# A change to a kernel

A Trainium2 kernel in raw Bass. Each change is traced through the code before it is run; then its result is given, and at the end why.

## The inputs

The reference program's inputs, by name, type and shape:

~~~text
L0_attn_x: float32 [4, 512, 128]
L0_attn_w_qkv: float32 [384, 128]
L0_attn_b_qkv: float32 [384]
L0_attn_w_out: float32 [128, 128]
L0_attn_b_out: float32 [128]
L0_ffn_Wg: float32 [128, 8]
L0_ffn_W1: float32 [8, 128, 256]
L0_ffn_b1: float32 [8, 256]
L0_ffn_W2: float32 [8, 256, 128]
L0_ffn_b2: float32 [8, 128]
L0_c: float32 [4, 128]
L0_wmod: float32 [128, 768]
L1_attn_Wq: float32 [128, 128]
L1_attn_Wk: float32 [128, 128]
L1_attn_Wv: float32 [128, 128]
L1_attn_Wo: float32 [128, 128]
L1_attn_bo: float32 [128]
L1_attn_betas: float32 [1, 4, 1, 1]
L1_attn_mem: float32 [4, 32, 32]
L1_attn_z: float32 [4, 32, 1]
L1_ffn_Wqkv: float32 [6, 128, 3072]
L1_ffn_q_scale: float32 [6, 64]
L1_ffn_k_scale: float32 [6, 64]
L1_ffn_Wo: float32 [6, 1024, 128]
L1_ffn_ln_g: float32 [6, 128]
L1_ffn_ln_b: float32 [6, 128]
L1_ffn_W1: float32 [6, 128, 682]
L1_ffn_b1: float32 [6, 682]
L1_ffn_W2: float32 [6, 341, 128]
L1_ffn_b2: float32 [6, 128]
L1_c: float32 [4, 128]
L1_wmod: float32 [128, 768]
~~~

## The kernel

This version passes the check below. Parts that the changes do not touch are left out, as marked.

~~~python
import math
from contextlib import ExitStack
import numpy as np
import concourse.bass as bass
from concourse import mybir
F32 = mybir.dt.float32
F32R = mybir.dt.float32r
BF16 = mybir.dt.bfloat16
ALU = mybir.AluOpType
ACT = mybir.ActivationFunctionType
AX = mybir.AxisListType
P = 128
B = 4
S = 512
T = S // P
EPS = 1e-5
BIG = -1e30
# ... lines 18 to 20 left out
DEPTH, HL, DL, WIN = 6, 16, 64, 32
INNER = HL * DL
PAIRS = HL // 2
DI = int(P * 4 * 2 / 3)
CH = [(0, P), (P, P), (2 * P, DI - 2 * P)]
FFC = len(CH)
GW = 32
G = P // GW
# ... lines 29 to 31 left out
def shape_constants():
# ... lines 33 to 36 left out
    alibi = np.where(d <= 0, d, BIG).astype(f)
    causal = np.where(d <= 0, 0.0, BIG).astype(f)
# ... lines 39 to 42 left out
    first = ok & ~((p[:, None] < WIN) & (j < WIN))
    wmask = np.stack([np.where(ok, 0.0, BIG), np.where(first, 0.0, BIG)], 1).astype(f)
    half = np.arange(0, DL, 2, dtype=f)
# ... lines 46 to 50 left out
    power = (t - S // 2) / f(WIN // 2)
# ... lines 52 to 63 left out
class Chain:
    def __init__(self, eng, sem, base=0):
        self.eng, self.sem, self.base, self.n = eng, sem, base, 0
# ... lines 67 to 69 left out
    def mark(self, ins):
        ins.then_inc(self.sem, 1)
        self.n += 1
    def settle(self):
        self.eng.wait_ge(self.sem, self.base + self.n)
DVE_A = 64
def build(nc, ins, out):
    ctx = ExitStack()
# ... lines 78 to 89 stand in the diff
        rot = sb("rot", [P, 4, T, DL])
        rev = sb("rev", [P, T, NE])
# ... lines 92 to 100 left out
        cw = sb("cw", [P, 3, 2, B])
        modT = sb("modT", [P, B, NMOD])
        gsgn = sb("gsgn", [P, B, NMOD])
        gneg = sb("gneg", [P, B, NMOD])
# ... lines 105 to 111 stand in the diff
        qks = sb("qks", [P, 2, DEPTH, DL])
        lcol = sb("lcol", [P, DEPTH, 9])
        lcur = sb("lcur", [P, 9])
        rtab = sb("rtab", [P, 4, T, DL])
# ... lines 116 to 128 stand in the diff
        Qm = nc.alloc_sbuf_tensor_at("Qm", [P, 2, S], F32R, offset=slab_at + 8 * G * S)
        ARENA = 27504
        arena = sb("arena", [P, ARENA])
        class Area:
            def __init__(self):
                self.at = 0
# ... lines 135 to 169 left out
        wmod = setup.take(2, 6 * P)
        rt = a.take(12, T * NE)
# ... lines 172 to 178 stand in the diff
        ss = a.take(2, 2 * HL).rearrange("p k (h u) -> p k h u", u=2)
        rr = a.take(2, HL)
        Vt = a.take(T, INNER)
        qT = a.take(PAIRS, P)
        kT = a.take(PAIRS, WIN + S)
# ... lines 184 to 191 left out
        fa = a.take(FFC, S)
        V2 = slab[:, 0:G * INNER].rearrange("p (b w f) -> p b w f", b=2, w=G)
        On = slab[:, G * INNER:(G + 1) * INNER]
        pj = ctx.enter_context(nc.psum_tensor("pj", [P, 2, S], F32))
        tr = ctx.enter_context(nc.psum_tensor("tr", [P, 2, S], F32))
        sc = ctx.enter_context(nc.psum_tensor("sc", [P, 2, S], F32))
        oo = ctx.enter_context(nc.psum_tensor("oo", [P, 2, S], F32))
# ... lines 199 to 204 left out
        ld_q, ld_k, ld_v, ld_wo, ld_ff = sem("ld_q"), sem("ld_k"), sem("ld_v"), sem("ld_wo"), sem("ld_ff")
        st_out = sem("st_out")
        dve_c, pool_c = sem("dve_c"), sem("pool_c")
        zeroed, passed = sem("zeroed"), sem("passed")
# ... lines 209 to 225 left out
        lg_mm, lg_sub, lg_exp, routed, s_tr, s_ev = (
            sem("lg_mm"), sem("lg_sub"), sem("lg_exp"), sem("routed"), sem("s_tr"), sem("s_ev"))
# ... lines 228 to 234 stand in the diff
            sem("qk_tr"), sem("qk_cp"), sem("sc_mm"), sem("t_sub"), sem("e_exp"), sem("ri_ok"))
        e_tr, on_ok, on_tr = sem("e_tr"), sem("on_ok"), sem("on_tr")
        v2_in = (sem("v2_even"), sem("v2_odd"))
        pt_cp, o_mm, o_cp, wo_mm, y_att, xs_f = (
            sem("pt_cp"), sem("o_mm"), sem("o_cp"), sem("wo_mm"), sem("y_att"), sem("xs_f"))
        w1_mm, gelu_ev, ff_ev, w2_mm, y_ff = (
            sem("w1_mm"), sem("gelu_ev"), sem("ff_ev"), sem("w2_mm"), sem("y_ff"))
        lnb_in, lnb_var, lnb_rstd, lnb_norm, lnb_back, lnb_out = (
            sem("lnb_in"), sem("lnb_var"), sem("lnb_rstd"), sem("lnb_norm"), sem("lnb_back"), sem("lnb_out"))
        wmask_ok = sem("wmask_ok")
        lc_ok = sem("lc_ok")
# ... lines 246 to 250 left out
        LNB = (lnb_in, lnb_var, lnb_rstd, lnb_norm, lnb_back, lnb_out, lnb_bn, lnb_ag)
        LNA_BANKS = [(tr[:, 0], tr[:, 1]) if i in (0, 7) else (sc[:, 1], oo[:, 1]) if i in (3, 4)
# ... lines 253 to 258 stand in the diff
                eng.wait_ge(s_, v_)
        def apart(eng):
            eng.sem_inc(passed, 1)
        block = ctx.enter_context(nc.Block())
        N_CONST = []
# ... lines 264 to 288 stand in the diff
                sp.dma_start(dst, src, allow_slow_non_contiguous=True).then_inc((ld_const, ld_late)[late], 16)
                N_CONST.append(late)
            load(ident[:, :], ins["ident"])
# ... lines 292 to 299 left out
            sp.wait_ge(zeroed, 1)
            for j in range(2):
                for c in range(3):
                    load(bst[c * GW:(c + 1) * GW, 0, j, :],
                         ins["L0_attn_b_qkv"][j * P:(j + 1) * P].rearrange("(g r) -> r g", g=G))
            load(bv[:, :], ins["L0_attn_b_qkv"][2 * P:3 * P].partition_broadcast(P))
# ... lines 306 to 312 stand in the diff
                sp.dma_start(xtok, x_v[bass.ds(b, 1)].rearrange("a p t k -> (a p) t k")).then_inc(ld_x, 16)
            load_x(0)
            load(wg[:, :], ins["L0_ffn_Wg"], 1)
            load(mw1, ins["L0_ffn_W1"].rearrange("e k h -> k e h"), 1)
            load(mw2, ins["L0_ffn_W2"].rearrange("e (c k) n -> k e c n", c=2), 1)
            for c in range(2):
                load(mb1[:, :, c], ins["L0_ffn_b1"][:, c * P:(c + 1) * P].rearrange("e k -> k e"), 1)
# ... lines 320 to 326 stand in the diff
                load(memz[h * D1:(h + 1) * D1, P + h:P + h + 1], ins["L1_attn_z"][h], 1)
            load(wmask[:, :, :], ins["wmask"], 1)
            load(rot[:, :, :, :], ins["rot"], 1)
# ... lines 330 to 333 left out
            for k, (o, n) in enumerate(CH):
                for part_ in range(2):
                    load(lcol[0:n, :, 3 + 3 * part_ + k],
                         ins["L1_ffn_b1"][:, part_ * DI + o:part_ * DI + o + n].rearrange("l k -> k l"), 1)
# ... lines 338 to 350 stand in the diff
                sp.dma_start(wo[:, :, :], w_v[bass.ds(l, 1)].rearrange("a k p n -> (a k) p n")
                             ).then_inc(ld_wo, 16)
            def ff_weights(l):
                wait(sp, w2_mm, l * B)
                apart(sp)
                sp.dma_start(w1[:, :], ins["L1_ffn_W1"][bass.ds(l, 1)].rearrange("a k n -> (a k) n")
                             ).then_inc(ld_ff, 16)
                for k, (o, n) in enumerate(CH):
                    sp.dma_start(w2[0:n, k, :],
                                 ins["L1_ffn_W2"][bass.ds(l, 1), o:o + n, :].rearrange("a k n -> (a k) n")
                                 ).then_inc(ld_ff, 16)
            def windows(g, t):
                sp.wait_ge(v_cp, g * 2 + 2)
                apart(sp)
                wait(sp, o_mm, g - 1)
                apart(sp)
                for u in range(2):
                    f = slice(u * S, (u + 1) * S)
                    for w in range(1, G):
                        sp.dma_start(V2[u * DL:(u + 1) * DL, t % 2, w, :],
                                     Vt[(w - 1) * WIN:(w + 1) * WIN, t, f]).then_inc(v2_in[t % 2], 16)
                    sp.dma_start(V2[u * DL + WIN:(u + 1) * DL, t % 2, 0, :], Vt[0:WIN, t, f]
                                 ).then_inc(v2_in[t % 2], 16)
                    if t > 0:
# ... lines 375 to 391 stand in the diff
            run_slots(sp, slot)
            out_v = out.rearrange("b (t p) k -> b p t k", p=P)
            with sp.Fori(0, B) as b:
                sp.wait_ge(f_cp, b + 1)
                sp.dma_start(out_v[bass.ds(b, 1)].rearrange("a p t k -> (a p) t k"), xn[:, :, :]
                             ).then_inc(st_out, 16)
            sp.wait_ge(st_out, 16 * B)
# ... lines 399 to 404 left out
        def _(pe):
            def mm(o, l, r, start=True, stop=True, **k):
                return nc.tensor.matmul(o, l, r, start=start, stop=stop, **k)
            def tp(o, i):
                return nc.tensor.transpose(o, i, ident[0:i.shape[0], 0:i.shape[0]])
            def norm_in(sems, bank, src):
                for t in range(T):
                    last = tp(bank[:, t * P:(t + 1) * P], src[:, t * P:(t + 1) * P])
                last.then_inc(sems[0], 1)
            def norm_back(sems, bank, k):
                pe.wait_ge(sems[3], k + 1)
                for t in range(T):
                    last = tp(bank[:, t * P:(t + 1) * P], xn[:, t, :])
                last.then_inc(sems[4], 1)
# ... lines 419 to 579 left out
            def project(g, t, c):
                if c < 2:
# ... lines 582 to 588 stand in the diff
                    pr = 4 * (j % 2) + u
                    last = tp(tr[:, j % 2, u * P:(u + 1) * P], ra[:, t % 2, j // 2, pr * P:(pr + 1) * P])
# ... lines 591 to 596 left out
            def turn_out(g, j):
                pe.wait_ge(on_ok, g + 1)
# ... lines 599 to 602 left out
            def window_scores(g, t, u):
                pe.wait_ge(qk_cp, g * 4 + 4)
                wait(pe, t_sub, g)
# ... lines 606 to 616 left out
            def values(n, g, t):
# ... lines 618 to 620 left out
                wait(pe, on_ok, g)
# ... lines 622 to 630 left out
            def ff_up(m, k):
                o, w = CH[k]
# ... lines 633 to 651 stand in the diff
                    for j in range(2):
                        if c_:
                            pe.wait_ge(qk_cp, g * 4 - 4 + j + 1)
                        else:
                            pe.wait_ge(o_cp, g * 2 - 6 + j + 1)
                        turn_probs(g - 2, j)
                def turn_q():
                    for j in range(2):
                        if isinstance(g, int) and g == 2:
                            pe.wait_ge(qk_cp, 2 + j + 1)
                        wait(pe, o_cp, g * 2 - 6 + j + 1)
                        turn(g - 1, t - 1, j)
                def turn_k():
                    for j in range(2):
                        if d_:
                            pe.wait_ge(pt_cp, g * 2 - 4 + j + 1)
                        else:
                            pe.wait_ge(qk_cp, g * 4 - 4 + j + 1)
                        turn(g - 1, t - 1, 2 + j)
                def out_():
                    for j in range(2):
                        if c_:
# ... lines 674 to 752 stand in the diff
            with pe.Fori(0, B) as b:
                pe.wait_ge(x_fin, b + 1)
# ... lines 755 to 759 left out
        def _(ve):
            v = nc.vector
            def ln_stats(sems, bank, k):
                ve.wait_ge(sems[0], k + 1)
                for t in range(T):
                    last = v.bn_stats(stats[:, t, :], bank[:, t * P:(t + 1) * P])
                last.then_inc(sems[6], 1)
                ve.wait_ge(sems[6], k + 1)
                apart(ve)
                for t in range(T):
                    last = v.bn_aggr(mv[:, t, :], stats[:, t, :])
                last.then_inc(sems[7], 1)
                ve.wait_ge(sems[7], k + 1)
                v.tensor_scalar(rstd[:, :], mv[:, :, 1], EPS, None, ALU.add).then_inc(sems[1], 1)
            def ln_apply(sems, bank, k):
                ve.wait_ge(sems[2], k + 1)
                for t in range(T):
                    last = v.tensor_scalar(xn[:, t, :], bank[:, t * P:(t + 1) * P], mv[:, t, 0:1],
                                           rstd[:, t:t + 1], ALU.subtract, ALU.mult)
                last.then_inc(sems[3], 1)
# ... lines 780 to 1012 left out
            def clamp(g, k):
                ve.wait_ge(ss_ok, g * 4 + 2 * k + 2)
                wait(ve, qk_rdy, g * 2 - 2 + k + 1)
                apart(ve)
                v.tensor_reduce(rr[:, k, :], ss[:, k, :, :], AX.X, ALU.max).then_inc(r_ok, 1)
            def soft1(g):
# ... lines 1019 to 1022 left out
                v.tensor_tensor(Tm.rearrange("p (a u) b -> p u a b", u=2),
                                sc[:, :, :].rearrange("p u (a b) -> p u a b", b=2 * WIN),
                                mx.rearrange("p (u a) -> p u a", u=2).unsqueeze(3)
                                .broadcast_to([P, 2, PAIRS, 2 * WIN]), ALU.subtract).then_inc(t_sub, 1)
            def soft2(g):
                ve.wait_ge(e_exp, g + 1)
                v.tensor_reduce(sm, Ex, AX.X, ALU.add).then_inc(sm_ok, 1)
                ve.wait_ge(sm_ok, g + 1)
                v.reciprocal(ri, sm).then_inc(ri_ok, 1)
            def weighted(g):
                ve.wait_ge(ri_ok, g + 1)
                wait(ve, on_tr, g * 2)
                ve.wait_ge(o_mm, g + 1)
                apart(ve)
                v.tensor_tensor(On.rearrange("p (a u d) -> p u a d", u=2, d=DL),
# ... lines 1038 to 1043 stand in the diff
                    v.tensor_tensor(rtab[:, 2 * k], rot[:, 2 * k], qv.broadcast_to([P, T, DL]), ALU.mult)
                    for u in range(2):
                        h_ = slice(u * DL // 2, (u + 1) * DL // 2)
                        o_ = slice((1 - u) * DL // 2, (2 - u) * DL // 2)
                        last = v.tensor_tensor(rtab[:, 2 * k + 1, :, h_], rot[:, 2 * k + 1, :, h_],
                                               qks[:, k, bass.ds(l, 1), o_].broadcast_to([P, T, DL // 2]),
                                               ALU.mult)
                last.then_inc(tabs, 1)
                ve.wait_ge(tabs, l + 1)
                apart(ve)
            def ff_gate(m, k):
                w = CH[k][1]
                ve.wait_ge(gelu_ev, m * FFC + k + 1)
# ... lines 1057 to 1115 stand in the diff
                ch = Chain(ve, dve_c, b * 2 + dve_setup + B // 2 * DVE_A)
                wait(ve, f_tr, b)
                ch.do(v.tensor_copy(mcur[:, 0:1, :], modT[:, bass.ds(b, 1), :]))
                ch.do(v.tensor_scalar(tmp[:, :], YT[:, bass.ds(b * S, S)], mcur[:, 0, 6 + GB:7 + GB], None,
                                      ALU.mult))
                v.tensor_tensor(xcur[:, 0, :], XT[:, bass.ds(b * S, S)], tmp[:, :], ALU.add).then_inc(x_fin, 1)
                ve.wait_ge(f_tr, b + 1)
                wait(ve, st_out, b * 16)
# ... lines 1124 to 1128 left out
        def _(ac):
            def act(o, i, f, **k):
                return nc.scalar.activation(o, i, f, **k)
# ... lines 1132 to 1134 left out
            def ln_finish(sems, bank, k, scale, bias, dst):
                ac.wait_ge(sems[4], k + 1)
                act(dst, bank, ACT.Identity, scale=scale, bias=bias).then_inc(sems[5], 1)
            def norm_end(p, i):
                c_, s_ = LN_COLS[i // 2]
# ... lines 1140 to 1148 left out
            def attention(p, k, u_):
# ... lines 1150 to 1193 left out
                act(oTs, tr[:, 0], ACT.Copy).then_inc(of_ev, 1)
# ... lines 1195 to 1208 left out
            with ac.Fori(0, B // 2) as p:
                ac.wait_ge(mod_cur, p + 1)
                norm_end(p, 0)
                for k in range(2):
                    attention(p, k, 0)
                    attention(p, k, 1)
                    if k == 0:
                        ac.wait_ge(ld_late, n_late)
                        experts(p, 0)
# ... lines 1218 to 1229 stand in the diff
            def copy_v(g, t, c):
                ac.wait_ge(pj_mm, g * 6 + c + 5)
                act(Vt[:, t, :].rearrange("p (u a d) -> p a u d", u=2, d=DL)[:, 4 * c:4 * c + 4],
                    pj[:, c].rearrange("p (a u d) -> p a u d", u=2, d=DL), ACT.Copy).then_inc(v_cp, 1)
            def take_qk_part(g, t, j):
# ... lines 1235 to 1238 left out
                act(dst, src, ACT.Copy).then_inc(qk_cp, 1)
            def take_probs(g, j):
                ac.wait_ge(e_tr, g * 2 + j + 1)
                if j == 0:
                    wait(ac, o_mm, g)
                act(PT[:, 4 * j:4 * j + 4, :], tr[:, j].rearrange("p (a b) -> p a b", b=P), ACT.Copy
                    ).then_inc(pt_cp, 1)
            def take_out(g, t, j):
                ac.wait_ge(on_tr, g * 2 + j + 1)
                act(oT[:, 4 * j:4 * j + 4, t * P:(t + 1) * P], tr[:, j].rearrange("p (a b) -> p a b", b=P),
                    ACT.Copy).then_inc(o_cp, 1)
            def gelu(m, k):
                w = CH[k][1]
# ... lines 1252 to 1263 stand in the diff
                    ac.wait_ge(t_sub, g)
                    wait(ac, e_tr, g * 2 - 2)
# ... lines 1266 to 1279 stand in the diff
                    square(g, 1)
# ... lines 1281 to 1328 stand in the diff
            p_ = nc.gpsimd
            ch = Chain(gp, pool_c)
            p_.memset(bst[:, :, :, :], 0.0).then_inc(zeroed, 1)
            p_.memset(memz[:, :], 0.0).then_inc(zeroed, 1)
            p_.memset(lcol[:, :, :], 0.0).then_inc(zeroed, 1)
            ch.do(p_.memset(half_neg[:, :], -0.5))
            gp.wait_ge(ld_const, n_const)
            def power(sems, k):
                gp.wait_ge(sems[1], k + 1)
                p_.tensor_tensor(rstd[:, :], rstd[:, :], half_neg[:, 0:T], ALU.pow).then_inc(sems[2], 1)
            def mask_heads(p, u_):
                b, hb, sbs, gb, ab, li = places(p, 0, u_)
                for h in range(H0):
# ... lines 1342 to 1344 left out
                    gp.wait_ge(st_lo, ab * 2 * G + 2 * g_ + 1)
                    if h >= 2:
                        gp.wait_ge(scores, (hb + h - 1) * T)
# ... lines 1348 to 1350 left out
            with gp.Fori(0, B // 2) as p:
                power(LNA, p * 8)
                mask_heads(p, 0)
                mask_heads(p, 1)
# ... lines 1355 to 1361 stand in the diff
                gp.wait_ge(rot_ev, g * 4 + 2 * k + 2)
                r_ = ra[:, t % 2, k, :]
                p_.tensor_tensor(r_, r_, rb[:, k, :], ALU.add).then_inc(sum_ok, 1)
                gp.wait_ge(r_ok, g * 2 + k + 1)
                p_.tensor_tensor(rr[:, k, :], rr[:, k, :], half_neg[:, 0:HL], ALU.pow).then_inc(pow_ok, 1)
                gp.wait_ge(sum_ok, g * 2 + k + 1)
                gp.wait_ge(pow_ok, g * 2 + k + 1)
# ... lines 1369 to 1382 stand in the diff
        'L1_attn_Wv', 'L1_attn_Wo', 'L1_attn_bo', 'L1_attn_betas', 'L1_attn_mem', 'L1_attn_z',
        'L1_ffn_Wqkv', 'L1_ffn_q_scale', 'L1_ffn_k_scale', 'L1_ffn_Wo', 'L1_ffn_ln_g', 'L1_ffn_ln_b',
# ... lines 1385 to 1398 left out
~~~

## The check

Each version is built for the chip and then run in the instruction-level simulator with its race detector on. The run must end, and the outputs must be finite and agree with the reference within bounds. A version can fail by a data race, a semaphore race, a deadlock, NaN or inf, wrong values, a read of memory that it has not written, or a refusal by the build. The simulator fills memory that was never written with NaN and refuses most reads of bytes that still belong to an earlier tile.

## Change 1, to the kernel above

~~~diff
--- before.py
+++ after.py
@@ -78,12 +78,15 @@
     with ctx:
         def sb(name, shape, dt=F32):
             return ctx.enter_context(nc.sbuf_tensor(name, shape, dt))
+        def here():
+            return (nc.sbuf_base + 31) // 32 * 32
         def sem(name):
             return ctx.enter_context(nc.semaphore(name))
         ident = sb("ident", [P, P])
         identb = sb("identb", [P, P], BF16)
-        alibi = sb("alibi", [P, S])
-        causal = sb("causal", [P, S])
+        biases_at = here()
+        biases = sb("biases", [P, 2, S])
+        alibi, causal = biases[:, 0, :], biases[:, 1, :]
         hm = sb("hm", [P, GW // D0])
         wmask = sb("wmask", [P, 2, 2 * WIN])
         wmaskb = sb("wmaskb", [P, 2, 2 * WIN], BF16)
@@ -105,7 +108,11 @@
         mcur = sb("mcur", [P, 2, NMOD])
         memz = sb("memz", [P, P + H1])
         beta = sb("beta", [P, 3, H1])
-        wqkv = sb("wqkv", [P, 3 * INNER])
+        wqkv_at = here()
+        wqkv = sb("wqkv", [P, 3, INNER])
+        w_lo = nc.alloc_sbuf_tensor_at("w_lo", [P, 3, INNER], F32R, offset=wqkv_at)
+        w_hi = (sb("wq_hi", [P, INNER], F32R), sb("wk_hi", [P, INNER], F32R),
+                nc.alloc_sbuf_tensor_at("wv_hi", [P, INNER], F32R, offset=biases_at))
         wo = sb("wo", [P, PAIRS, P])
         w1 = sb("w1", [P, 2 * DI])
         w2 = sb("w2", [P, FFC, P])
@@ -116,13 +123,17 @@
         XT = sb("XT", [P, B * S])
         YT = sb("YT", [P, B * S])
         xcur = sb("xcur", [P, 2, S])
+        hT_at = here()
         hT = sb("hT", [P, 2, S])
+        xs_lo = nc.alloc_sbuf_tensor_at("xs_lo", [P, S], F32R, offset=hT_at + 4 * S)
         xn = sb("xn", [P, T, P])
         stats = sb("stats", [P, T, 6])
         mv = sb("mv", [P, T, 2])
         rstd = sb("rstd", [P, T])
+        tmp_at = here()
         tmp = sb("tmp", [P, S])
-        slab_at = nc.sbuf_base
+        xs_hi = nc.alloc_sbuf_tensor_at("xs_hi", [P, S], F32R, offset=tmp_at)
+        slab_at = here()
         slab = sb("slab", [P, (2 * G + 2) * S])
         Qst = nc.alloc_sbuf_tensor_at("Qst", [P, G, S], F32R, offset=slab_at)
         Kst = nc.alloc_sbuf_tensor_at("Kst", [P, G, S], F32R, offset=slab_at + 4 * G * S)
@@ -172,7 +183,7 @@
         rs4 = a.take(6, T)
         sT = a.take(S)
         a = Area()
-        xsA, xsF, hB = tmp, xcur[:, 0, :], hT[:, 0, :]
+        xsF, hB = xcur[:, 0, :], hT[:, 0, :]
         ra = a.take(2, 2 * INNER).rearrange("p r (k n) -> p r k n", k=2)
         rb = a.take(2, INNER)
         sq = a.take(2, S)
@@ -228,7 +239,8 @@
         m_h, m_relu, m_bc, m_sc, m_y = (
             sem("m_h"), sem("m_relu"), sem("m_bc"), sem("m_sc"), sem("m_y"))
         y_in = sem("y_in")
-        xs_a, tabs = sem("xs_a"), sem("tabs")
+        xs_h, xs_m, xs_l, tabs = sem("xs_h"), sem("xs_m"), sem("xs_l"), sem("tabs")
+        wh_ok, wl_ok = (sem("wq_h"), sem("wk_h"), sem("wv_h")), (sem("wq_l"), sem("wk_l"), sem("wv_l"))
         pj_mm, sq_ev, rot_ev, ss_ok, qk_rdy, v_cp = (
             sem("pj_mm"), sem("sq_ev"), sem("rot_ev"), sem("ss_ok"), sem("qk_rdy"), sem("v_cp"))
         qk_tr, qk_cp, sc_mm, t_sub, e_exp, ri_ok = (
@@ -253,6 +265,7 @@
                      else (oo[:, 0], oo[:, 1]) for i in range(8)]
         LN_COLS = ((CA, SA), (CB, SB), (6 + CA, 6 + SA), (6 + CB, 6 + SB))
         FFB = (sc, tr, oo)
+        LD_W = (ld_q, ld_k, ld_v)
         LNB_BANKS = (oo[:, 0], oo[:, 1])
         def wait(eng, s_, v_):
             if not (isinstance(v_, int) and v_ <= 0):
@@ -264,25 +277,34 @@
         NB = DEPTH * B
         NTILE = NB * T
         class Slot:
-            def __init__(self, n, t, l, b, m, lm=None, ym=None, new=True, c_=True, d_=True):
-                self.args = (n, t, new, c_, d_, m, lm)
-                self.l, self.b, self.ym = l, b, ym
-                self.starts = new and t == 0 and isinstance(b, int)
-                self.later = new and isinstance(b, int) and not isinstance(l, int)
+            def __init__(self, l, b, t):
+                self.l, self.b, self.t = l, b, t
+                self.n = l * B + b
+                self.g = self.n * T + t
+                first, last = isinstance(l, int) and l == 0, isinstance(l, int) and l == DEPTH
+                self.later = not isinstance(l, int)
+                self.new = not last
+                self.c_ = t < 1 and b == 0 if last else not (first and b == 0 and t < 1)
+                self.d_ = t < 2 and b == 0 if last else not (first and b == 0 and t < 2)
+                self.m1 = None if (first and b < 1) or (last and b > 0) else self.n - 1
+                self.m2 = None if first and b < 2 else self.n - 2
+                self.l1 = l if b >= 1 else l - 1
+                self.l2 = l if b >= 2 else l - 1
+                self.y0, self.y1, self.y2 = ((b - k) % B * S for k in range(3))
+                self.ahead = None if last or (b == B - 1 and isinstance(l, int) and l == DEPTH - 1) else (b + 1) % B * S
         def run_slots(eng, slot):
+            tiles = [(b, t) for b in range(B) for t in range(T)]
+            for b, t in tiles[:-1]:
+                slot(Slot(0, b, t))
+            with eng.Fori(1, DEPTH) as l:
+                slot(Slot(l - 1, *tiles[-1]))
+                for b, t in tiles[:-1]:
+                    slot(Slot(l, b, t))
+            slot(Slot(DEPTH - 1, *tiles[-1]))
             for t in range(T):
-                slot(Slot(0, t, 0, 0, m=None, c_=t >= 1, d_=t >= 2))
-            with eng.Fori(1, B) as b:
-                for t in range(T):
-                    slot(Slot(b, t, 0, b, m=b - 1, lm=0, ym=b - 1))
-            with eng.Fori(1, DEPTH) as l:
-                for t in range(T):
-                    slot(Slot(l * B, t, l, 0, m=l * B - 1, lm=l - 1, ym=B - 1))
-                with eng.Fori(1, B) as b:
-                    for t in range(T):
-                        slot(Slot(l * B + b, t, l, b, m=l * B + b - 1, lm=l, ym=b - 1))
-            for t in range(T):
-                slot(Slot(NB, t, DEPTH, 0, m=NB - 1, lm=DEPTH - 1, ym=B - 1, new=False, c_=t < 1, d_=t < 2))
+                slot(Slot(DEPTH, 0, t))
+            for t in range(2):
+                slot(Slot(DEPTH, 1, t))
         @block.sync
         def _(sp):
             def load(dst, src, late=0):
@@ -306,7 +328,7 @@
             load(bout[:, 0:1], ins["L0_attn_b_out"].unsqueeze(1))
             load(bout[:, 1:2], ins["L1_attn_bo"].unsqueeze(1))
             load(hm[:, :], ins["hm"])
-            load(alibi[:, :], ins["alibi"])
+            load(alibi, ins["alibi"])
             x_v = ins["L0_attn_x"].rearrange("b (t p) k -> b p t k", p=P)
             def load_x(b):
                 sp.wait_ge(x_tr, b + 1)
@@ -320,7 +342,7 @@
             load(mb2[:, :], ins["L0_ffn_b2"], 1)
             load(rev[:, :, :], ins["rev"], 1)
             load_x(1)
-            load(causal[:, :], ins["causal"], 1)
+            load(causal, ins["causal"], 1)
             sp.wait_ge(zeroed, 3)
             for h in range(H1):
                 load(memz[h * D1:(h + 1) * D1, h * D1:(h + 1) * D1], ins["L1_attn_mem"][h], 1)
@@ -338,13 +360,12 @@
             with sp.Fori(2, B) as b:
                 load_x(b)
             w_v = ins["L1_ffn_Wo"].rearrange("l (p k) n -> l k p n", k=P)
-            def qkv_weights(l):
-                for k, s_ in enumerate((ld_q, ld_k, ld_v)):
-                    wait(sp, pj_mm, l * (6 * T * B) - 4 + 2 * k if not (isinstance(l, int) and l == 0) else 0)
-                    apart(sp)
-                    sp.dma_start(wqkv[:, k * INNER:(k + 1) * INNER],
-                                 ins["L1_ffn_Wqkv"][bass.ds(l, 1), :, k * INNER:(k + 1) * INNER]
-                                 .rearrange("a k n -> (a k) n")).then_inc(s_, 16)
+            def qkv_weights(l, k):
+                wait(sp, pj_mm, (l * (T * B) - 1) * 6 + 2 + 2 * k)
+                apart(sp)
+                sp.dma_start(wqkv[:, k, :],
+                             ins["L1_ffn_Wqkv"][bass.ds(l, 1), :, k * INNER:(k + 1) * INNER]
+                             .rearrange("a k n -> (a k) n")).then_inc(LD_W[k], 16)
             def wo_weights(l):
                 wait(sp, wo_mm, l * (2 * B))
                 apart(sp)
@@ -375,17 +396,21 @@
                         sp.dma_start(V2[u * DL:u * DL + WIN, t % 2, 0, :], Vt[P - WIN:P, t - 1, f]
                                      ).then_inc(v2_in[t % 2], 16)
             def slot(s_):
-                n, t, new, c_, d_, m, lm = s_.args
-                g = n * T + t
-                if s_.later and t == 0:
-                    qkv_weights(s_.l)
-                if c_:
+                l, b, t, g = s_.l, s_.b, s_.t, s_.g
+                if s_.later and b == 0 and t == 0:
+                    qkv_weights(l, 2)
+                if s_.c_:
                     windows(g - 1, (t - 1) % T)
-                if s_.later and t == 2:
-                    wo_weights(s_.l)
-                if s_.later and t == 3:
-                    ff_weights(s_.l)
-            qkv_weights(0)
+                if s_.later and b == 0 and t == 2:
+                    wo_weights(l)
+                if s_.later and b == 1 and t == 1:
+                    ff_weights(l)
+                if s_.ahead is not None and b == B - 1 and t == T - 1:
+                    qkv_weights(l + 1, 0)
+                    qkv_weights(l + 1, 1)
+            for k in range(3):
+                sp.dma_start(wqkv[:, k, :], ins["L1_ffn_Wqkv"][0, :, k * INNER:(k + 1) * INNER]
+                             ).then_inc(LD_W[k], 16)
             wo_weights(0)
             ff_weights(0)
             sp.wait_ge(zeroed, 7)
@@ -582,7 +607,11 @@
                     wait(pe, v_cp, g * 2 - 1 + c)
                 else:
                     pe.wait_ge(rot_ev, g * 4 + c - 1)
-                mm(pj[:, c % 2], xsA[:, t * P:(t + 1) * P], wqkv[:, c * S:(c + 1) * S]).then_inc(pj_mm, 1)
+                x_, w_ = slice(t * P, (t + 1) * P), slice(c % 2 * S, (c % 2 + 1) * S)
+                k = c // 2
+                mm(pj[:, c % 2], xs_hi[:, x_], w_hi[k][:, w_], stop=False)
+                mm(pj[:, c % 2], xs_hi[:, x_], w_lo[:, k, w_], start=False, stop=False)
+                mm(pj[:, c % 2], xs_lo[:, x_], w_hi[k][:, w_], start=False).then_inc(pj_mm, 1)
             def turn(g, t, j):
                 pe.wait_ge(qk_rdy, g * 2 + j // 2 + 1)
                 for u in range(4):
@@ -633,19 +662,19 @@
                 mm(FFB[k][0:w, 0], w1[:, DI + o:DI + o + w], hB)
                 mm(FFB[k][0:w, 1], w1[:, o:o + w], hB).then_inc(w1_mm, 1)
             def slot(s_):
-                n, t, new, c_, d_, m, lm = s_.args
-                g = n * T + t
+                l, b, t, n, g = s_.l, s_.b, s_.t, s_.n, s_.g
+                new, c_, d_, m1, m2 = s_.new, s_.c_, s_.d_, s_.m1, s_.m2
                 n2, t2 = (n, t - 2) if t >= 2 else (n - 1, t + 2)
-                ff = m is not None
+                tiles = g - 2 if new or b == 0 and t < 3 else NTILE
                 def values_():
-                    if ff and t == 0:
-                        pe.wait_ge(y_ff, m + 1)
-                    if ff and t == 1:
-                        pe.wait_ge(y_att, m * 2 + 1)
-                    if ff and t == 2:
-                        pe.wait_ge(y_att, m * 2 + 2)
-                    if ff and t == 3:
-                        pe.wait_ge(lnb_out, m + 1)
+                    if t == 0 and m1 is not None:
+                        pe.wait_ge(y_att, m1 * 2 + 1)
+                    if t == 1 and m2 is not None:
+                        pe.wait_ge(y_ff, m2 + 1)
+                    if t == 2 and m1 is not None:
+                        pe.wait_ge(y_att, m1 * 2 + 2)
+                    if t == 3 and m1 is not None:
+                        pe.wait_ge(lnb_out, m1 + 1)
                     values(n2, g - 2, t2)
                 def turn_probs_():
                     pe.wait_ge(e_exp, g - 1)
@@ -674,79 +703,82 @@
                             pe.wait_ge(qk_cp, g * 4 - 4 + 2 + j + 1)
                         else:
                             pe.wait_ge(pt_cp, g * 2 - 4 + j + 1)
-                        if ff and t == 3:
-                            pe.wait_ge(ff_ev, m * FFC + 2)
+                        if t == 0 and m2 is not None:
+                            pe.wait_ge(ff_ev, m2 * FFC + 2)
                         turn_out(g - 2, j)
-                def wo_half(i):
+                def wo_half(m, i):
                     pe.wait_ge(o_cp, (m * T + 2 + 2 * i) * 2)
-                    pe.wait_ge(on_ok, g - 2)
-                    if i == 0:
-                        pe.wait_ge(ld_wo, lm * 16 + 16)
                     half = slice(i * (S // 2), (i + 1) * (S // 2))
                     for p_ in range(PAIRS):
                         last = mm(oo[:, 0, half], wo[:, p_, :], oT[:, p_, half], start=(p_ == 0),
                                   stop=(p_ == PAIRS - 1))
                     last.then_inc(wo_mm, 1)
                 if new:
-                    if s_.starts:
-                        pe.wait_ge(ld_q, s_.l * 16 + 16)
+                    if b == 0 and t == 0:
+                        pe.wait_ge(wl_ok[0], l + 1)
                     if t < 2:
-                        pe.wait_ge(xs_a, n * 2 + t + 1)
+                        pe.wait_ge(xs_l, n * 2 + t + 1)
                     project(g, t, 0)
                     project(g, t, 1)
                 if c_:
                     turn_q()
-                if ff and 1 <= t <= 2:
-                    wo_half(t - 1)
-                if ff and t == 3:
-                    norm_back(LNB, LNB_BANKS[1], m)
+                if t == 0 and m2 is not None:
+                    pe.wait_ge(t_sub, g - 1 if c_ else NTILE)
+                    if b == 2:
+                        pe.wait_ge(ld_ff, s_.l2 * 64 + 64)
+                    ff_up(m2, 0)
+                if t == 1 and m2 is not None:
+                    for k, (o, w) in enumerate(CH):
+                        pe.wait_ge(ff_ev, m2 * FFC + 3)
+                        last = mm(oo[:, 0], w2[0:w, k, :], fa[0:w, k, :], start=(k == 0), stop=(k == FFC - 1))
+                    last.then_inc(w2_mm, 1)
+                if t == 2 and m1 is not None:
+                    pe.wait_ge(on_ok, g - 2)
+                    wo_half(m1, 1)
                 if new:
-                    if s_.starts:
-                        pe.wait_ge(ld_k, s_.l * 16 + 16)
+                    if b == 0 and t == 0:
+                        pe.wait_ge(wl_ok[1], l + 1)
                     project(g, t, 2)
                 if d_:
                     turn_probs_()
-                if ff and t == 3:
-                    pe.wait_ge(lnb_out, m + 1)
-                    pe.wait_ge(t_sub, g - 1 if new else NTILE)
-                    pe.wait_ge(ld_ff, lm * 64 + 64)
-                    ff_up(m, 0)
+                if t == 3 and m1 is not None:
+                    norm_back(LNB, LNB_BANKS[1], m1)
                 if c_:
                     turn_k()
+                if new:
+                    project(g, t, 3)
                 if d_:
                     values_()
-                if new:
-                    project(g, t, 3)
+                if t == 0 and m2 is not None:
+                    if c_:
+                        pe.wait_ge(qk_cp, g * 4)
+                    ff_up(m2, 1)
                 if c_:
-                    if ff and t == 3:
-                        pe.wait_ge(ff_ev, m * FFC + 1)
+                    if t == 0 and m2 is not None:
+                        pe.wait_ge(ff_ev, m2 * FFC + 1)
                     window_scores(g - 1, (t - 1) % T, 0)
                 if new:
-                    if s_.starts:
-                        pe.wait_ge(ld_v, s_.l * 16 + 16)
+                    if b == 0 and t == 0:
+                        pe.wait_ge(wl_ok[2], l + 1)
                     project(g, t, 4)
-                if ff and t == 3:
-                    pe.wait_ge(qk_cp, g * 4 if new else NTILE * 4)
-                    pe.wait_ge(o_cp, g * 2 - 4 if new else NTILE * 2)
-                    ff_up(m, 1)
                 if c_:
                     window_scores(g - 1, (t - 1) % T, 1)
+                if t == 0 and m2 is not None:
+                    pe.wait_ge(on_ok, g - 1 if d_ else NTILE)
+                    ff_up(m2, 2)
+                if d_:
+                    out_()
+                if t == 2 and m1 is not None:
+                    pe.wait_ge(xs_f, m1 + 1)
+                    pe.wait_ge(on_ok, g - 1 if d_ else NTILE)
+                    norm_in(LNB, LNB_BANKS[0], xsF)
                 if new:
                     project(g, t, 5)
-                if ff and t == 3:
-                    pe.wait_ge(on_ok, g - 1 if d_ else NTILE)
-                    ff_up(m, 2)
-                if d_:
-                    out_()
-                if ff and t == 2:
-                    pe.wait_ge(xs_f, m + 1)
-                    pe.wait_ge(on_ok, g - 1 if d_ else NTILE)
-                    norm_in(LNB, LNB_BANKS[0], xsF)
-                if ff and t == 3:
-                    for k, (o, w) in enumerate(CH):
-                        pe.wait_ge(ff_ev, m * FFC + 3)
-                        last = mm(oo[:, 0], w2[0:w, k, :], fa[0:w, k, :], start=(k == 0), stop=(k == FFC - 1))
-                    last.then_inc(w2_mm, 1)
+                if new and t == 3:
+                    if b == 0:
+                        pe.wait_ge(ld_wo, l * 16 + 16)
+                    pe.wait_ge(on_ok, g - 1)
+                    wo_half(n, 0)
             pe.wait_ge(wmask_ok, 1)
             run_slots(pe, slot)
             pe.wait_ge(y_ff, NB + 1)
@@ -1038,6 +1070,9 @@
                                 oo[:, :, :].rearrange("p u (a d) -> p u a d", d=DL),
                                 ri.rearrange("p (a u) -> p u a", u=2).unsqueeze(3)
                                 .broadcast_to([P, 2, PAIRS, DL]), ALU.mult).then_inc(on_ok, 1)
+            def weights_low(l, k):
+                ve.wait_ge(wh_ok[k], l + 1)
+                v.tensor_tensor(w_lo[:, k, :], wqkv[:, k, :], w_hi[k][:, :], ALU.subtract).then_inc(wl_ok[k], 1)
             def tables(l):
                 for k in range(2):
                     qv = qks[:, k, bass.ds(l, 1), :]
@@ -1057,59 +1092,64 @@
                 v.scalar_tensor_tensor(out=fa[0:w, k, :], in0=FFB[k][0:w, 1], scalar=lcur[0:w, 3 + k:4 + k],
                                        in1=ge[0:w, k, :], op0=ALU.add, op1=ALU.mult).then_inc(ff_ev, 1)
             def slot(s_):
-                n, t, new, c_, d_, m, lm = s_.args
-                g = n * T + t
-                ff = m is not None
-                y = YT[:, bass.ds(s_.ym * S, S)] if ff else None
+                l, b, t, n, g = s_.l, s_.b, s_.t, s_.n, s_.g
+                new, c_, d_, m1, m2 = s_.new, s_.c_, s_.d_, s_.m1, s_.m2
                 def add_attention(i):
-                    half = YT[:, bass.ds(s_.ym * S + i * (S // 2), S // 2)]
-                    ve.wait_ge(wo_mm, m * 2 + i + 1)
+                    half = YT[:, s_.y1 + i * (S // 2):s_.y1 + (i + 1) * (S // 2)]
+                    ve.wait_ge(wo_mm, m1 * 2 + i + 1)
                     apart(ve)
                     v.tensor_tensor(half, oo[:, 0, i * (S // 2):(i + 1) * (S // 2)], half, ALU.add
                                     ).then_inc(y_att, 1)
-                if s_.starts:
-                    tables(s_.l)
-                if ff and t == 3:
-                    ln_apply(LNB, LNB_BANKS[0], m)
+                if new and b == 0 and t == 0:
+                    tables(l)
                 if new:
                     wait(ve, qk_tr, g * 4 - 8 + 2)
                     rotate(g, t, 0)
                     lengths(g, 0)
-                if d_:
-                    soft2(g - 2)
+                if t == 3 and m1 is not None:
+                    ln_apply(LNB, LNB_BANKS[0], m1)
                 if new:
                     rotate(g, t, 1)
                     lengths(g, 1)
                     clamp(g, 0)
-                if ff and 1 <= t <= 2:
-                    add_attention(t - 1)
-                if ff and t == 3:
-                    ve.wait_ge(lc_ok, m + 1)
-                    ff_gate(m, 0)
+                if t == 0 and m1 is not None:
+                    add_attention(0)
+                if t == 1 and m2 is not None:
+                    y = YT[:, s_.y2:s_.y2 + S]
+                    ve.wait_ge(w2_mm, m2 + 1)
+                    apart(ve)
+                    v.scalar_tensor_tensor(out=y, in0=oo[:, 0], scalar=lcur[:, 2:3], in1=y,
+                                           op0=ALU.add, op1=ALU.add).then_inc(y_ff, 1)
+                if t == 2 and m1 is not None:
+                    add_attention(1)
+                if d_:
+                    soft2(g - 2)
+                if t == 0 and m2 is not None:
+                    ff_gate(m2, 0)
                 if new:
                     wait(ve, qk_tr, g * 4 - 8 + 4)
                     rotate(g, t, 2)
                     lengths(g, 2)
+                if d_:
+                    weighted(g - 2)
+                if new:
                     rotate(g, t, 3)
                     lengths(g, 3)
                     clamp(g, 1)
-                if d_:
-                    weighted(g - 2)
-                if ff and t == 3:
-                    ff_gate(m, 1)
+                if t == 0 and m2 is not None:
+                    ff_gate(m2, 1)
                 if c_:
                     soft1(g - 1)
-                if ff and t == 2:
-                    ln_stats(LNB, LNB_BANKS[0], m)
-                if ff and t == 3:
-                    ff_gate(m, 2)
-                    ve.wait_ge(w2_mm, m + 1)
-                    apart(ve)
-                    v.scalar_tensor_tensor(out=y, in0=oo[:, 0], scalar=lcur[:, 2:3], in1=y,
-                                           op0=ALU.add, op1=ALU.add).then_inc(y_ff, 1)
+                if t == 0 and m2 is not None:
+                    ff_gate(m2, 2)
+                if t == 2 and m1 is not None:
+                    ln_stats(LNB, LNB_BANKS[0], m1)
+                if s_.ahead is not None and b == B - 1 and t == T - 1:
+                    weights_low(l + 1, 1)
             v.tensor_copy(wmaskb[:, :, :], wmask[:, :, :]).then_inc(wmask_ok, 1)
             ve.sem_inc(y_ff, 1)
-            ve.wait_ge(zeroed, 8)
+            ve.wait_ge(zeroed, 9)
+            weights_low(0, 1)
             run_slots(ve, slot)
             ve.wait_ge(y_ff, NB + 1)
             def finish(b):
@@ -1218,12 +1258,16 @@
                         experts(p, 1)
                 norm_end(p, 7)
             hp = P // 2
-            ac.wait_ge(zeroed, 8)
+            ac.wait_ge(zeroed, 9)
             ac.wait_ge(y_in, B + 1)
             def shifted(dst, y, lo, hi):
                 act(dst[0:hp, lo:hi], y[0:hp, lo:hi], ACT.Copy)
                 a_ = max(lo, 1)
                 return act(dst[hp:P, a_:hi], y[hp:P, a_ - 1:hi - 1], ACT.Copy)
+            def weights_high(l, k):
+                ac.wait_ge(LD_W[k], l * 16 + 16)
+                apart(ac)
+                act(w_hi[k][:, :], wqkv[:, k, :], ACT.Copy).then_inc(wh_ok[k], 1)
             def square(g, c):
                 ac.wait_ge(pj_mm, g * 6 + c + 1)
                 act(sq[:, c % 2], pj[:, c % 2], ACT.Square).then_inc(sq_ev, 1)
@@ -1252,12 +1296,14 @@
                 ac.wait_ge(w1_mm, m * FFC + k + 1)
                 act(ge[0:w, k, :], FFB[k][0:w, 0], ACT.Gelu, bias=lcur[0:w, 6 + k:7 + k]).then_inc(gelu_ev, 1)
             def slot(s_):
-                n, t, new, c_, d_, m, lm = s_.args
-                g, g2, t2 = n * T + t, n * T + t - 2, (t - 2) % T
-                ff = m is not None
+                l, b, t, n, g = s_.l, s_.b, s_.t, s_.n, s_.g
+                new, c_, d_, m1, m2 = s_.new, s_.c_, s_.d_, s_.m1, s_.m2
+                g2, t2 = g - 2, (t - 2) % T
                 def out_():
                     if t == 2:
-                        wait(ac, wo_mm, n * 2)
+                        wait(ac, wo_mm, n * 2 - 1)
+                    if t == 0:
+                        wait(ac, wo_mm, n * 2 - 2)
                     for j in range(2):
                         take_out(g2, t2, j)
                 def exp_():
@@ -1266,14 +1312,7 @@
                     wait(ac, sm_ok, g - 1)
                     apart(ac)
                     act(Ex, Tm, ACT.Exp, scale=8.0).then_inc(e_exp, 1)
-                y0 = YT[:, bass.ds(s_.b * S, S)] if new and t == 0 else None
                 if new:
-                    if t == 0:
-                        if not (isinstance(s_.l, int) and s_.l == 0):
-                            ac.wait_ge(y_ff, n - B + 2)
-                        wait(ac, pj_mm, n * (6 * T) - 18)
-                        apart(ac)
-                        shifted(xsA, y0, 0, P).then_inc(xs_a, 1)
                     wait(ac, ss_ok, g * 4 - 1)
                     square(g, 0)
                     wait(ac, ss_ok, g * 4)
@@ -1281,48 +1320,62 @@
                 if c_:
                     take_qk_part(g - 1, (t - 1) % T, 0)
                     take_qk_part(g - 1, (t - 1) % T, 1)
-                if ff and t == 3:
-                    ac.wait_ge(lc_ok, m + 1)
-                    ln_finish(LNB, LNB_BANKS[1], m, lcur[:, 0:1], lcur[:, 1:2], hB)
+                if new and t == 0:
+                    wait(ac, pj_mm, n * (6 * T))
+                    apart(ac)
+                    shifted(xs_hi, YT[:, s_.y0:s_.y0 + S], P, S).then_inc(xs_h, 1)
+                if t == 0 and m2 is not None:
+                    gelu(m2, 0)
                 if new:
-                    if t == 0:
-                        wait(ac, pj_mm, n * (6 * T))
-                        apart(ac)
-                        shifted(xsA, y0, P, S).then_inc(xs_a, 1)
                     ac.wait_ge(ss_ok, g * 4 + 1)
                     square(g, 2)
                 if d_:
                     take_probs(g2, 0)
                     take_probs(g2, 1)
-                if ff and t == 3:
-                    gelu(m, 0)
+                if t == 3 and m1 is not None:
+                    ac.wait_ge(lc_ok, m1 + 1)
+                    ln_finish(LNB, LNB_BANKS[1], m1, lcur[:, 0:1], lcur[:, 1:2], hB)
                 if c_:
                     take_qk_part(g - 1, (t - 1) % T, 2)
                     take_qk_part(g - 1, (t - 1) % T, 3)
                 if new:
                     ac.wait_ge(ss_ok, g * 4 + 2)
                     square(g, 3)
-                if ff and t == 2:
-                    y = YT[:, bass.ds(s_.ym * S, S)]
-                    ac.wait_ge(y_att, m * 2 + 2)
+                if t == 0 and m2 is not None:
+                    gelu(m2, 1)
+                if t == 2 and m1 is not None:
+                    ac.wait_ge(y_att, m1 * 2 + 2)
                     apart(ac)
-                    shifted(xsF, y, 0, S).then_inc(xs_f, 1)
-                    ac.wait_ge(y_ff, m + 1)
+                    shifted(xsF, YT[:, s_.y1:s_.y1 + S], 0, S).then_inc(xs_f, 1)
+                    wait(ac, y_ff, n)
                     apart(ac)
-                    act(lcur[:, :].unsqueeze(1), lcol[:, bass.ds(lm, 1), :], ACT.Copy).then_inc(lc_ok, 1)
+                    act(lcur[:, :].unsqueeze(1), lcol[:, bass.ds(s_.l1, 1), :], ACT.Copy).then_inc(lc_ok, 1)
+                if s_.ahead is not None and t == 3:
+                    if b == B - 1:
+                        weights_high(l + 1, 0)
+                    if not (isinstance(l, int) and l == 0 and b < B - 1):
+                        ac.wait_ge(y_ff, n + 1 - B + 2)
+                    ac.wait_ge(pj_mm, n * (6 * T) + 6)
+                    apart(ac)
+                    shifted(xs_hi, YT[:, s_.ahead:s_.ahead + S], 0, P).then_inc(xs_h, 1)
                 if new:
                     wait(ac, o_mm, g - T + 2)
+                    if b == 0 and t == 0:
+                        weights_high(l, 2)
                     copy_v(g, t, 0)
-                if ff and t == 3:
-                    gelu(m, 1)
+                if t == 0 and m2 is not None:
+                    gelu(m2, 2)
+                if s_.ahead is not None and b == B - 1 and t == 3:
+                    weights_high(l + 1, 1)
+                if d_:
+                    out_()
                 if new:
                     copy_v(g, t, 1)
-                if ff and t == 3:
-                    gelu(m, 2)
-                if d_:
-                    out_()
                 if c_:
                     exp_()
+            weights_high(0, 0)
+            shifted(xs_hi, YT[:, 0:S], 0, P).then_inc(xs_h, 1)
+            weights_high(0, 1)
             run_slots(ac, slot)
         @block.gpsimd
         def _(gp):
@@ -1355,7 +1408,7 @@
                 for i in range(3, 8):
                     power(LNA, p * 8 + i)
             gp.wait_ge(y_in, B + 1)
-            for area in (kT[:, :, 0:WIN], V2, xsA[:, 0:1], xsF[:, 0:1]):
+            for area in (kT[:, :, 0:WIN], V2, tmp[:, 0:1], hT[:, 1, 0:1], xsF[:, 0:1]):
                 p_.memset(area, 0.0).then_inc(zeroed, 1)
             p_.memset(ss[:, :, :, 1], 1e-24).then_inc(zeroed, 1)
             def normed(g, t, k):
@@ -1369,14 +1422,42 @@
                 r3 = r_.rearrange("p (h d) -> p h d", d=DL)
                 p_.tensor_tensor(r3, r3, rr[:, k, :].unsqueeze(2).broadcast_to([P, HL, DL]), ALU.mult
                                  ).then_inc(qk_rdy, 1)
+            def low_half(k, y, lo, hi):
+                gp.wait_ge(xs_h, k)
+                apart(gp)
+                hp = P // 2
+                p_.tensor_tensor(xs_lo[0:hp, lo:hi], y[0:hp, lo:hi], xs_hi[0:hp, lo:hi], ALU.subtract
+                                 ).then_inc(xs_m, 1)
+                gp.wait_ge(xs_m, k)
+                a_ = max(lo, 1)
+                p_.tensor_tensor(xs_lo[hp:P, a_:hi], y[hp:P, a_ - 1:hi - 1], xs_hi[hp:P, a_:hi], ALU.subtract
+                                 ).then_inc(xs_l, 1)
+                gp.wait_ge(xs_l, k)
+                apart(gp)
+            def weights_low(l, k):
+                gp.wait_ge(wh_ok[k], l + 1)
+                p_.tensor_tensor(w_lo[:, k, :], wqkv[:, k, :], w_hi[k][:, :], ALU.subtract).then_inc(wl_ok[k], 1)
             def slot(s_):
-                n, t, new, c_, d_, m, lm = s_.args
-                g = n * T + t
-                if m is not None and t == 3:
-                    power(LNB, m)
-                if new:
+                l, b, t, n, g = s_.l, s_.b, s_.t, s_.n, s_.g
+                if t == 3 and s_.m1 is not None:
+                    power(LNB, s_.m1)
+                if s_.new:
+                    if t == 0:
+                        wait(gp, qk_rdy, g * 2)
+                        low_half(n * 2 + 2, YT[:, s_.y0:s_.y0 + S], P, S)
                     normed(g, t, 0)
+                    if b == 0 and t == 0:
+                        weights_low(l, 2)
+                    if s_.ahead is not None and t == 3:
+                        gp.wait_ge(qk_rdy, g * 2 + 1)
+                        if b == B - 1:
+                            weights_low(l + 1, 0)
+                            gp.wait_ge(wl_ok[0], l + 2)
+                        low_half(n * 2 + 3, YT[:, s_.ahead:s_.ahead + S], 0, P)
                     normed(g, t, 1)
+            weights_low(0, 0)
+            gp.wait_ge(wl_ok[0], 1)
+            low_half(1, YT[:, 0:S], 0, P)
             run_slots(gp, slot)
 _INS = ['L0_attn_x', 'L0_attn_w_qkv', 'L0_attn_b_qkv', 'L0_attn_w_out', 'L0_attn_b_out', 'L0_ffn_Wg',
         'L0_ffn_W1', 'L0_ffn_b1', 'L0_ffn_W2', 'L0_ffn_b2', 'L0_c', 'L0_wmod', 'L1_attn_Wq', 'L1_attn_Wk',
~~~

### Trace

1. Inventory.
 - `here()` rounds `nc.sbuf_base` up to 32. `biases` [P,2,S] replaces `alibi` and `causal`.
 - `w_lo` lies on `wqkv`, `wv_hi` on `biases`, `xs_hi` on `tmp`, `xs_lo` on `hT[:,1]`. `wq_hi` and `wk_hi` are new.
 - Semaphores: `xs_a` becomes `xs_h/xs_m/xs_l`, and six weight ones are added.
 - `Slot` and `run_slots` rotate the loop by one tile and delay the feed-forward to batch `m2 = n-2`.
 - SP: `qkv_weights` is split by k, and `ff_weights` moves to b=1, t=1.
 - PE: `project` makes three matmuls; the ff, wo and norm pieces move.
 - DVE, ACT, Pool: moved pieces, plus `weights_high`, `weights_low`, `low_half`. `zeroed` goes from 8 to 9.

2. Overlay sizes. `biases` holds 2·512·4 = 4096 B, and `wv_hi` needs 1024·4 = 4096. `w_lo` is 12288 on 12288. `xs_lo` starts at 4·S = 2048, exactly `hT[:,1]`. `Qm` ends at 16384+4096 = 20480, the slab size. Real growth is 8192 B. The visible large tensors (arena 110016, slab 20480, XT+YT 16384, `wqkv` 12288 and the rest) reach about 205000 B with the new ones, against about 212,800. Lines 92 to 100 are left out, so no total can be formed. Whether the allocator aligns as `here()` assumes is not printed either.

3. `zeroed`. Three early memsets, then five areas, then `ss`: 3+5+1 = 9, which ACT and DVE await. SP keeps `zeroed, 7`; V2 is the fifth increment, so it is covered. Column 0 on partitions 64..127 is never written by `shifted` or `low_half` (`a_ = 1`). The memsets of `tmp[:, 0:1]` and `hT[:, 1, 0:1]` fill it before ACT passes 9, and Pool's `low_half(1)` follows through `xs_h`.

4. Does `wv_hi` overwrite a live mask? Its first write is `weights_high(0,2)` in slot (0,0,0), after ACT's `y_in, B + 1`. The mask reads belong to the earlier stage whose result `y_in` announces; the increments are in left-out lines.

5. Activation counts. `xs_h` is 1 before the slots, 2n+2 at t=0 and 2n+3 at t=3. Pool calls `low_half` with 1, 2n+2, 2n+3: 1,2,3,4,5. PE waits `xs_l` 2n+1 at t=0 and 2n+2 at t=1. The counts match. The overwrite of columns 0..P at t=3 waits `pj_mm, n*24+6`, which is all of tile 0. The rest at t=0 waits 24n, all of the previous batch. `pj_mm` sits on the third matmul, so both halves have been consumed. The `xs_m`/`xs_l` waits separate the Pool subtractions.

6. Is YT ready for the look-ahead? At (n,3) ACT waits `y_ff ≥ n-1`. Batch n+1 of the preceding layer is m = n-3, and m finished means y_ff = m+2 = n-1, reached in slot (n-1,1). For n=3 this is 2, batch 0 done. Layer 0 with b<3 needs none.

7. Weights. At (l,3,3), g = 16(l+1)-1. SP waits `pj_mm` 6g+2 for q and 6g+4 for k; v is loaded next slot after 6(g+1). Each is the last projection reading that k. ACT waits `LD_W[k]`, writes hi, then Pool (q,v) or DVE (k) writes lo in place, then PE waits `wl_ok[k], l+1`. The loop's l=5 trip loads layer 5 from `Slot(4,3,3)`, and the final `Slot(5,3,3)` has `ahead` None.

8. Cycle through Pool at (l,3,3)? Pool does `normed(g,0)`, then waits for ACT's hi part before `normed(g,1)`. ACT reaches it after `square(g,3)`, needing `pj_mm` 6g+4. PE's project 3 needs `rot_ev` 4g+2, and `turn_k` there concerns g-1, whose qk is ready. `clamp(g,1)` needs `qk_rdy` 2g only. Nothing on that path needs `normed(g,1)`. At (l,0,0) v needs `weights_high(l,2)`, which follows `gelu(m2,1)`; PE issues `ff_up(m2,1)` before project 4. No cycle.

9. PSUM oo over one batch, n=6, g=24..27.
 - t=0: `add_attention(0)` reads the half written at (5,3), and `values_` waits `y_att` 11. `ff_up(4,2)` waits `on_ok` 23, so tile 22 has left oo.
 - t=1: the w2 product waits `ff_ev` 15, all three gates of m=4; values waits `y_ff` 5. DVE's earlier increment makes batch m=4 the sixth count, so 5 must be checked.

10. Correction to step 9: m2=4 gives `pe.wait_ge(y_ff, m2 + 1)` = 5, while `ve.sem_inc(y_ff, 1)` makes batch 3 done equal 5. Does values(23) at t=1 then overwrite oo[:,0] before DVE reads it? The initial increment's position is on DVE before `run_slots`. If it adds to the count, batch m yields m+2, consistent with ACT's `n + 1 - B + 2` and `wait(ac, y_ff, n)`. The removed code used `pe.wait_ge(y_ff, m + 1)` in the next slot at t=0. In the new t=1 slot, PE goes on through project 2, whose `rot_ev` needs DVE's rotate 0 only, before `y_ff`. Then project 3 needs `rot_ev` 4g+2, rotate 1, also before `y_ff`.

11. Does any other wait before values(23) cover it? In slot g=25, `turn_probs_` waits `e_exp` 24, an earlier slot. `turn_k` waits `pt_cp` for the probabilities of tile 23, and ACT's `take_probs` follows `square(g,2)`. That square waits `ss_ok, g*4+1`: lengths(g,0), before `y_ff`. ACT's `square(g,3)` comes after `take_qk_part`, and PE does not await it. Project 3 waits rotate 1, which precedes `lengths(g,1)`, `clamp(g,0)` and then the `y_ff` instruction. `values` itself waits `on_ok, 23` (previous slot), `v2_in`, and `pt_cp` perhaps. So `y_ff` 5 is the only guard, and it depends on the count: does the sequence really start at 1?

12. Final counts: `pe.wait_ge(y_ff, NB + 1)` at the end means all NB batches plus the initial one. Hence batch 4 done is 6, and the value 5 is met by batch 3. The printed waits do not order DVE's read of oo[:,0] in slot (n,1) before `values(n2, g-2, t2)` writes both oo banks. For n=2, m2=0: the wait is 1, met by the initial increment alone. DVE reads oo[:,0] after `w2_mm`, behind rotate 1, lengths 1 and clamp 0, while PE needs only rotate 1 plus `turn_k`. The Trainium skill's PSUM page says two engines on one bank and quadrant at once collide, and that synchronisation is by semaphore. First occurrence is tile slot (0,2,1).

13. Remaining places. `wo_half(m1,1)` at t=2 waits `on_ok` g-2, and weighted follows `y_ff` on DVE, so that is closed. `lcur` is rewritten after y_ff ≥ n, batch n-2 done. `oT` waits 2n-1 and 2n-2 match the two wo halves. tr and sc for ff wait `qk_cp` 4g, `t_sub` g-1 and `ff_ev`. The tail slots (DEPTH,0..1) finish m2 = NB-1. No stall is seen.

14. Weighing. Every other path closes. The `y_ff` wait in `values_` is one short of the batch it should guard, and no printed wait between rotate 1 and values replaces it. Left-out lines of `values` could hold one, but their visible wait is for the older `on_ok`. The forecast is an unordered PE write against a DVE read of oo[:,0], first in slot (0,2,1).

Verdict before the run: it fails with a data race (chance of passing: 30 in 100).

### Result

The version read memory that it had not written, or went out of bounds.

~~~text
RuntimeError: Attempt to read data for sbuf tensor xs_hi_52 (id: 52) accessed memory that's potentially conflicting with
  - tmp (line 80, 
~~~

## Trying a fix

The message, cut after `tmp (line 80, `, says that a read through `xs_hi` met bytes which still count as `tmp`'s. `xs_hi` lies on `tmp`. `shifted` starts its upper half at `a_ = 1`, so column 0 of partitions 64 to 127 is filled only by the memset of `tmp[:, 0:1]`, and `project` reads `xs_hi[:, 0:128]` at tile 0. Step 3 took this memset as sufficient. The new name `xs_hi` over `tmp` set it off; `hT[:, 1, 0:1]` under `xs_lo` has the same slip. Both zeros must be written through the names that PE reads. A Pool subtraction of `half_neg` from itself does this in the F32R form that `low_half` uses. The patch also closes step 12's hole: batch `m2` done is `y_ff` `m2 + 2`, since the count starts at 1.

~~~diff
--- before.py
+++ after.py
@@ -671,5 +671,5 @@
                         pe.wait_ge(y_att, m1 * 2 + 1)
                     if t == 1 and m2 is not None:
-                        pe.wait_ge(y_ff, m2 + 1)
+                        pe.wait_ge(y_ff, m2 + 2)
                     if t == 2 and m1 is not None:
                         pe.wait_ge(y_att, m1 * 2 + 2)
@@ -1409,6 +1409,8 @@
                     power(LNA, p * 8 + i)
             gp.wait_ge(y_in, B + 1)
-            for area in (kT[:, :, 0:WIN], V2, tmp[:, 0:1], hT[:, 1, 0:1], xsF[:, 0:1]):
+            for area in (kT[:, :, 0:WIN], V2, xsF[:, 0:1]):
                 p_.memset(area, 0.0).then_inc(zeroed, 1)
+            for area in (xs_hi[:, 0:1], xs_lo[:, 0:1]):
+                p_.tensor_tensor(area, half_neg[:, 0:1], half_neg[:, 0:1], ALU.subtract).then_inc(zeroed, 1)
             p_.memset(ss[:, :, :, 1], 1e-24).then_inc(zeroed, 1)
             def normed(g, t, k):
~~~

Every byte of column 0 then belongs to `xs_hi` or `xs_lo` before PE reads it, and `zeroed` still ends at 3+5+1 = 9, with V2 among the first seven. The stricter `y_ff` wait cannot stall: DVE adds batch `m2` after `w2_mm`, rotate 1 and `clamp(g, 0)`, all of which PE and Pool have fed before `values`. Risks are another overlay fault further on, a race that the early stop hid, and left-out readers of `biases`. Chance of passing: 66 in 100.

The patched version failed with a data race.

~~~text
PsumBankConflict: PSUM bank conflict (core 0): Activation READ(oo) and the earlier PE WRITE(oo) both use PSUM bank 7, partitions 0-31, and nothing orders them: the earlier instruction is PE instruction #20201 and engine Activation is only synchronized with PE instructions through #20195. Two engines may not access one 2048-byte PSUM bank within the same 32-partition quadrant at the same time, reads included and whether or not their bytes overlap (here partitions 0-84 on PE and 0-127 on Activation): the bank is one single-ported RAM per partition and the hardware does not arbitrate. On trn2 the NEFF runs to completion and NRT reports TRAINIUM_NC_ERROR_TYPE_PSUM_COLLISION (NRT_EXEC_COMPLETED_WITH_ERR, code 1004), a colliding read can return corrupted data and a colliding Activation or DVE write is mostly dropped; measured for every pairing of a PE write, an Activation read or write and a DVE read or write in one block, clean across quadrants and across banks. Order the two with a semaphore wait, or put them on different banks. (neuron-cc's scheduler fences such pairs, in a pass concour
~~~

### A second try, on top of the first

The first fault is gone; another one that it hid now shows. Bank 7 is `oo[:, 1]`, and PE's partitions 0-84 are the 85 rows of `CH[2]`: the second matmul of `ff_up(m2, 2)`. Activation's read of 0-127 is `ln_finish` on `LNB_BANKS[1]`. From #20195, the last transpose of `norm_back`, to #20201 are six matmuls, exactly `ff_up` for k = 0, 1, 2, with nothing between. That fits only the tail: at `(DEPTH, 0, 3)` `d_` is False, so `values_`, which holds the only `lnb_out` wait, is skipped, and `(DEPTH, 1, 0)` goes straight on. Change 1 removed the `lnb_out` wait in front of `ff_up(m, 0)`. The same gap leaves `hB` unordered. A repair has to supply that wait for batch `m2` before `ff_up(m2, 0)`, which covers bank and `hB` alike.

~~~diff
--- before.py
+++ after.py
@@ -724,4 +724,5 @@
                     turn_q()
                 if t == 0 and m2 is not None:
+                    pe.wait_ge(lnb_out, m2 + 1)
                     pe.wait_ge(t_sub, g - 1 if c_ else NTILE)
                     if b == 2:
~~~

Batch `m2` is `m1` of the previous batch's t=3 slot, so its `ln_finish` raises `lnb_out` to `m2 + 1`. In steady slots `values_` has already waited for this count, so only the tail gains an order. ACT needs only `norm_back` and `lc_ok` there, both earlier, so no stall arises. The other tail slots without `values_` are covered: `xs_f` follows `y_att`, and `on_ok` and `t_sub` wait `NTILE`. What remains is numerical error or a race at the final stage. Chance of passing: 85 in 100.

The patched version passed the check.

The run confirms that the first fault and the tail's missing order are mended; the patched version was not run on a chip. The `lnb_out` wait cures that fault. In steady slots it repeats the wait that `values_` made at t=3, so it adds no order there; behind `norm_back` in slot (DEPTH,0,3) it would serve as well. The Pool zeros change only the owner of the bytes. The `y_ff` hunk was never tested alone, so it rests on the count.

## Why change 1 failed

The check refuses most reads of bytes that belong to another tensor, even when their values are right. The old kernel zeroed `xsA[:, 0:1]` and its matmul read `xsA`, which was `tmp` itself. By the code, a chip would read the same zeros under either name, since `zeroed` reaches 9 before `xs_h` is raised. For this fault only the checker objects.

The second fault is one of the program. As the Trainium skill's page "PSUM — Partial Sum Buffer" has it, a TensorE write and a ScalarE read in one bank and quadrant must be ordered by a semaphore, because the hardware does not arbitrate. The old kernel had `pe.wait_ge(lnb_out, m + 1)` in front of `ff_up(m, 0)` in every slot with a feed-forward, the tail included. `hB` in SBUF needs the same order, since `ff_up` reads what `ln_finish` writes. On a chip both could go wrong.

The trace in hindsight. Step 3 failed. It found the column that `shifted` and `low_half` leave out, then closed it with "The memsets of `tmp[:, 0:1]` and `hT[:, 1, 0:1]` fill it". It assumed that equal bytes suffice and did not ask under which name they were written. `nc.alloc_sbuf_tensor_at("xs_hi", ...)` beside a memset of `tmp`, with the stated refusal of bytes of an earlier tile, would have shown it.

The `y_ff` fault of steps 10 to 12 stands by the printed lines, though those left out of `values` could hold another wait: `m2 + 1` is met one batch early because of `ve.sem_inc(y_ff, 1)`, and the patched version has `m2 + 2`. It lies in slot (0,2,1), long after the first projection, so it could not be the first to show. No run reached that slot without the mended wait.

Step 14's "Every other path closes" is false, as the run of the first try showed. Step 13 looked at the tail for a stall and at tr and sc, but not at `oo[:, 1]` and `hB`. It did not ask which waits vanish with `values_` when `d_` is false.

To carry over. When a change lays a new tensor name over an old one, list every byte that is read under the new name and check that it was written under that same name, as this check requires, above all border columns filled once by a memset. When it moves work to a later slot, check in the tail, too, that each wait the work relies on is still issued, or that another one orders the same accesses.
